# A change to a kernel

A Trainium2 kernel in Tile for eight cores. Each change is traced through the code before it is run; then its result is given, and at the end why.

## The inputs

From the reference program:

~~~python
kernel_name = 'mk_early_fusion_d1_tok_img768_r4_0e612b'
~~~

The reference program's inputs, by name, type and shape, before any split over the cores:

~~~text
x: bfloat16 [32, 3, 224, 224]
txt: bfloat16 [32, 77, 192]
L0_tok_W: bfloat16 [192, 3, 16, 16]
L0_tok_b: bfloat16 [192]
L0_attn_dw_w: bfloat16 [192, 1, 9]
L0_attn_pw_w: bfloat16 [12, 16, 16]
L0_attn_pw_b: bfloat16 [192]
L0_attn_ak_w: bfloat16 [12, 9, 16]
L0_attn_ak_b: bfloat16 [108]
L0_attn_pt_w: bfloat16 [192, 192]
L0_attn_pt_b: bfloat16 [192]
L0_ffn_Wg: bfloat16 [192, 8]
L0_ffn_W1: bfloat16 [8, 192, 1024]
L0_ffn_W2: bfloat16 [8, 512, 192]
~~~

## The kernel

This version passes the check below. Parts that the changes do not touch are left out, as marked.

~~~python
import numpy as np
import ml_dtypes
import concourse.bass as bass
import concourse.tile as tile
from concourse import mybir
from concourse.libnrt import PhysicalAddress
from concourse.replica_groups import get_dma_mask_from_physical
from concourse.libnrt import logical_to_physical_core_id
BF = mybir.dt.bfloat16
F32 = mybir.dt.float32
U32 = mybir.dt.uint32
I32 = mybir.dt.int32
ALU = mybir.AluOpType
ACTF = mybir.ActivationFunctionType
AX = mybir.AxisListType
NB = 4
L = 333
D = 192
T = 111
NT = 3
# ... lines 21 to 23 left out
E = 8
HF = 512
CAP = int(1.2 * 32 * L / E)
REG = 768
CH = 256
RW = 196
# ... lines 30 to 34 left out
def _hilbert(p):
    n = 1 << p
    pts = np.zeros((n * n, 2), dtype=np.int32)
    for d in range(n * n):
        t, x, y, s = d, 0, 0, 1
        while s < n:
# ... lines 41 to 53 left out
def _consts():
# ... lines 55 to 64 left out
            q = pts[l, 0] * 14 + pts[l, 1]
            pm[q % 98, q // 98, col] = 1
        else:
            pm[l - 256, 2, col] = 1
    c["pm"] = pm.reshape(98, 3 * 384)
    ut = np.zeros((128, 256), np.float32)
    for r in range(128):
        ut[r, r + 1:128] = 1
        ut[r, 128:256] = 1
    c["ut"] = ut
    m1 = np.zeros((128, 12), np.float32)
    m2 = np.zeros((64, 12), np.float32)
    for i in range(128):
        m1[i, i // 16] = 1
    for i in range(64):
        m2[i, 8 + i // 16] = 1
    mk = np.zeros((128, 36), np.float32)
    mk[:, 0:12] = m1
    mk[0:64, 12:24] = m2
    for i in range(108):
        mk[i, 24 + i // 9] = 1
    c["mk"] = mk
    val = np.zeros((128, 256), np.float32)
    val[0, 0:T] = 1
    val[0, 128:256] = 1
    c["val"] = val
    io = np.tile(np.arange(8, dtype=np.float32), (128, 1))
    z = np.zeros((128, 3 * 384), np.float32)
    z[0:98] = c["pm"]
    a = np.concatenate([si, mk, io], axis=1)
# ... lines 95 to 100 stand in the diff
    out = outs[0]
    V, A, G, P, S = nc.vector, nc.scalar, nc.gpsimd, nc.tensor, nc.sync
    ca_np, cb_np = _consts()
    dr_a = nc.inline_tensor(ca_np, name="cst_a")
    dr_b = nc.inline_tensor(cb_np, name="cst_b")
    msk = np.zeros((8, 128), np.float32)
    for r in range(8):
        msk[r, 0:r * 16] = 1
    dr_mask = nc.inline_tensor(msk, name="cst_rmask")
    tk = np.zeros((128, 2, NT, 2), np.int32)
    for p in range(2):
        for t in range(NT):
            for k in range(2):
                tk[:, p, t, k] = (p * L + 3 * np.arange(128) + t) * 2 + k
    dr_tk = nc.inline_tensor(tk.reshape(128, 12), name="cst_tk")
    er = np.tile(np.arange(8, dtype=np.float32) * REG, (128, 1))
    dr_er = nc.inline_tensor(er, name="cst_er")
    xd = [nc.dram_tensor(f"xd{q}", [E * REG, RW], BF) for q in range(2)]
    yd = [nc.dram_tensor(f"yd{q}", [2 * L * 2, 192], BF) for q in range(2)]
    import contextlib
# ... lines 121 to 130 stand in the diff
        RV = big[:].rearrange("p (r f) -> p r f", r=8)
        X = [big[:, b * 3136:(b + 1) * 3136].rearrange("p (h w) -> p h w", h=14) for b in range(NB)]
        Wn = big[:, 12544:14080].rearrange("p (c f) -> p c f", c=2)
        Wp = big[:, 14080:15616].rearrange("p (c j o) -> p c j o", c=2, j=8)
        WT = big[0:96, 16128:18176].rearrange("p (j o) -> p j o", j=8)
        xin = ins["x"]
        csa = ct("csa", [128, 152 + 36 + 8])
        A.dma_start(csa[:], dr_a[:])
        si, mk, io8 = csa[:, 0:152], csa[:, 152:188], csa[:, 188:196]
        ident = si[:, 8:136]
        wv = ins["L0_tok_W"].rearrange("o c y x -> o (c y x)")
        A.dma_start(Wn[:, 0, :], wv[0:128, :])
        A.dma_start(Wn[:, 1, :], wv[64:192, :])
        def load_x(b):
            for c in range(3):
                (S if b < 2 else A).dma_start(X[b][c * 16:c * 16 + 16], xin[b, c].rearrange("(ph py) w -> py ph w", py=16))
        def shift_x(b):
            flat = big[:, b * 3136:(b + 1) * 3136]
            S.dma_start(flat[48:96, 0:3128], flat[0:48, 8:3136])
        for b in range(NB):
            load_x(b)
        for b in range(NB):
            shift_x(b)
        csb = ct("csb", [128, 1152 + 256 + 256])
        S.dma_start(csb[:], dr_b[:])
        pm = csb[:, 0:1152].rearrange("p (a b) -> p a b", a=3)
        ut = csb[:, 1152:1408]
        val = csb[:, 1408:1664]
        txt = ct("txt", [77, NB, 192])
        S.dma_start(txt[:], ins["txt"].rearrange("b l d -> l b d"))
# ... lines 161 to 164 left out
        with nc.allow_non_contiguous_dma(reason="small"):
            G.dma_start(tokb[:, 0:1], tb[0:128])
            G.dma_start(tokb[:, 1:2], tb[64:192])
        tokbf = ct("tokbf", [128, 2], F32)
        V.tensor_copy(tokbf[:], tokb[:])
        pwn = ct("pwn", [128, 2, 16])
        pww = ins["L0_attn_pw_w"].rearrange("h o i -> (h o) i")
        G.dma_start(pwn[:, 0, :], pww[0:128])
        G.dma_start(pwn[0:64, 1, :], pww[128:192])
        dww = ct("dww", [128, 2, 9])
        dwi = ins["L0_attn_dw_w"].rearrange("d o k -> d (o k)")
        G.dma_start(dww[:, 0, :], dwi[0:128])
        G.dma_start(dww[0:64, 1, :], dwi[128:192])
        G.dma_start(dww[64:128, 1, :], dwi[128:192])
        dwf = ct("dwf", [128, 2, 9], F32)
        V.tensor_copy(dwf[:], dww[:])
        akn = ct("akn", [108, 16])
        G.dma_start(akn[:], ins["L0_attn_ak_w"].rearrange("h k i -> (h k) i"))
        ptn = ct("ptn", [128, 2, 192])
        A.dma_start(ptn[:, 0, :], ins["L0_attn_pt_w"][0:128])
        A.dma_start(ptn[0:64, 1, :], ins["L0_attn_pt_w"][128:192])
        with nc.allow_non_contiguous_dma(reason="small"):
            G.dma_start(pwb[:, 0:1], pb[0:128])
            G.dma_start(pwb[0:64, 1:2], pb[128:192])
            G.dma_start(pwb[64:128, 1:2], pb[128:192])
        pwbf = ct("pwbf", [128, 2], F32)
        V.tensor_copy(pwbf[:], pwb[:])
        akbr = ct("akbr", [1, 108])
        G.dma_start(akbr[:], ins["L0_attn_ak_b"].rearrange("(o a) -> o a", o=1))
        ptbr = ct("ptbr", [1, 192])
        G.dma_start(ptbr[:], ins["L0_attn_pt_b"].rearrange("(o a) -> o a", o=1))
        tkt = ct("tkt", [128, 2, NT, 2], I32)
        A.dma_start(tkt[:], dr_tk.rearrange("p (a t k) -> p a t k", a=2, t=NT))
        ert = ct("ert", [128, 8], F32)
        A.dma_start(ert[:], dr_er[:])
        rmask = ct("rmask", [1, 128], F32)
        S.dma_start(rmask[:], dr_mask[bass.ds(pid, 1), :])
        WG = ct("WG", [128, 2, 8])
        G.memset(WG[0:64, 1, :], 0.0)
        A.dma_start(WG[:, 0, :], ins["L0_ffn_Wg"][0:128])
        A.dma_start(WG[64:128, 1, :], ins["L0_ffn_Wg"][128:192])
        W1 = ct("W1", [128, E, 2, 1024])
        W2 = ct("W2", [128, E, 4, 192])
        for e in range(E):
            G.memset(W1[0:64, e, 1, :], 0.0)
# ... lines 210 to 221 stand in the diff
                          Wn.rearrange("p c (r s j) -> p c s j r", s=2, j=8)[:, :, s])
        for c in range(2):
            for h in range(2):
                tp = ptp.tile([128, 1024], BF, name="tp")
                for i in range(4):
                    P.transpose(tp[0:96, i * 128:(i + 1) * 128], Wp[:, c, 4 * h + i, :], ident)
                A.copy(WT[:, 4 * h:4 * h + 4, c * 128:(c + 1) * 128], tp[0:96, 0:512].rearrange("p (j o) -> p j o", j=4))
        HB = [ct(f"HB{b}", [128, NT, 192]) for b in range(NB)]
        XT0 = [ct(f"XT0_{b}", [128, W]) for b in range(NB)]
        XT1 = [ct(f"XT1_{q}", [128, W]) for q in range(NB // 2)]
        XN = [ct(f"XN{b}", [128, NT, 256]) for b in range(NB)]
        H2 = [ct(f"H2_{b}", [128, NT, 192]) for b in range(NB)]
        XK = [ct(f"XK{b}", [128, NT, 2, RW]) for b in range(NB)]
        for t_ in (*XT0, *XT1):
            G.memset(t_[:, 0:4], 0.0)
            G.memset(t_[:, 388:W], 0.0)
        for t_ in XN:
            G.memset(t_[:, :, 192:256], 0.0)
        for b in range(NB):
            G.memset(XK[b][:, :, :, 194:196], 0.0)
            G.tensor_copy(XK[b][:, :, :, 192:194].bitcast(I32), tkt[:, b % 2].unsqueeze(3))
        OSB = ct("OSB", [128, NB, NT, 192])
        mh = ct("mh", [128, NT], F32)
        G.memset(mh[:], -0.5)
        TT = NB * NT
        OH = ct("OH", [128, TT, 16])
        WW = ct("WW", [128, TT, 2], F32)
# ... lines 249 to 264 stand in the diff
        def three():
            x0 = pmm.tile([128, 2, 256], F32, name="mm")
            x1 = pmm.tile([128, 2, 256], F32, name="mm")
            r = [x0[:, 0, 0:192], x0[:, 1, 0:192], x1[:, 0, 0:192]]
            return tuple(r) + (x0[:, :, 0:192],)
        def evac3(dst, src):
# ... lines 271 to 278 stand in the diff
                    P.matmul(yps[:, c * 196:(c + 1) * 196], lhsT=WT[:, j, c * 128:(c + 1) * 128], rhs=xv[:, j, :, :],
# ... lines 280 to 292 stand in the diff
                srcs.append((pm[0:77, 2, t * 128:t * 128 + 128], txt[:, b, :]))
# ... lines 294 to 300 stand in the diff
                tp = ptp.tile([128, 1024], BF, name="tp")
                for t in range(NT):
# ... lines 303 to 377 stand in the diff
                ca[key] = CA[(q, key)]
# ... lines 379 to 387 stand in the diff
                P.matmul(vps[t], lhsT=XT0[b][:, ls], rhs=PTW[:, 0, :], start=True, stop=False)
                P.matmul(vps[t], lhsT=XT1[q][:, ls], rhs=PTW[:, 1 + p, :], start=False, stop=False)
# ... lines 390 to 395 stand in the diff
                P.matmul(kv, lhsT=ca[p][:, t, :], rhs=AK[:, 0, :], start=True, stop=False)
# ... lines 397 to 415 stand in the diff
                    s, u = divmod(t + k - 4, 3)
                    P.matmul(sps[:, (k * 3 + u) * 12:(k * 3 + u) * 12 + 12], lhsT=si[:, 8 - s:136 - s], rhs=wt[:, t, k, :],
# ... lines 418 to 430 stand in the diff
                    P.matmul(aps[t], lhsT=si[:, 8 + s:136 + s], rhs=prs[u][:, k, :, :], start=(k == 0), stop=False)
# ... lines 432 to 463 stand in the diff
            mms = [(ut[0:T, 0:128], rep(b * NT + u, NT), 0) for u in range(NT)]
            mms += [(ident[0:T], rep(b * NT + u, NT - 1 - u), u + 1) for u in range(NT - 1)]
            if p:
                mms += [(ut[0:T, 128:256], rep((b - 1) * NT + u, NT), 0) for u in range(NT)]
# ... lines 468 to 495 stand in the diff
            xg = fk.tile([128, 2, 256], BF, name="xg")
# ... lines 497 to 504 stand in the diff
                        for c in range(2):
                            P.matmul(dst[:, i, :], lhsT=W1[:, e, c, off + j * 128:off + (j + 1) * 128],
                                     rhs=xg[:, c, :], start=(c == 0), stop=(c == 1))
# ... lines 508 to 514 stand in the diff
                             start=(j == 0), stop=(j == 3))
# ... lines 516 to 580 stand in the diff
        ov = out.rearrange("(r b) (p t) d -> b p r (t d)", b=NB, t=NT)
        def arms(engines):
            for arm in tc.SwitchCoreId(engines, n=256):
                me = arm.logical % 8
                l0 = arm.logical - me
# ... lines 586 to 593 stand in the diff
            for r in range(1, 8):
# ... lines 595 to 622 stand in the diff
~~~

## The check

Each version is built for the chip and then run in the instruction-level simulator with its race detector on. The run must end, and the outputs must be finite and agree with the reference within bounds. A version can fail by a data race, a semaphore race, a deadlock, NaN or inf, wrong values, a read of memory that it has not written, or a refusal by the build. The simulator fills memory that was never written with NaN and refuses most reads of bytes that still belong to an earlier tile. Tile gives a tile its slot at its first write; tiles of one tag take their slots in the order in which the code first writes them, while other ready work may be reordered; a deadlock over slots is found when the kernel is built.

## Change 1, to the kernel above

~~~diff
--- before.py
+++ after.py
@@ -95,6 +95,73 @@
     b2 = np.concatenate([z, ut, val], axis=1)
     return (np.ascontiguousarray(a).astype(ml_dtypes.bfloat16),
             np.ascontiguousarray(b2).astype(ml_dtypes.bfloat16))
+class Plan:
+    HOP = 0.2
+    def __init__(self, slots, limits):
+        self.limits = limits
+        self.free = {}
+        self.slots = {k: [0.0] * n for k, n in slots.items()}
+        self.done = {}
+        self.held = {}
+        self.rel = {}
+    def start(self, it):
+        if it["next"][0] == "acq":
+            tag = it["next"][1]
+            if self.held.get(tag, 0) >= self.limits[tag]:
+                return None
+            return max(it["t"], self.rel.get(tag, 0.0))
+        if it["next"][0] == "wait":
+            ks = it["next"][1]
+            if any(k not in self.done for k in ks):
+                return None
+            return max([it["t"]] + [self.done[k] for k in ks])
+        chain, slots = it["next"]
+        t = max(it["t"] + self.HOP, self.free.get(chain[0][0], 0.0))
+        for k, n in slots.items():
+            t = max(t, sorted(self.slots[k])[n - 1])
+        return t
+    def step(self, it):
+        t = self.start(it)
+        if it["next"][0] == "acq":
+            tag = it["next"][1]
+            self.held[tag] = self.held.get(tag, 0) + 1
+        elif it["next"][0] != "wait":
+            chain, slots = it["next"]
+            for e, c in chain:
+                t = max(t, self.free.get(e, 0.0)) + c
+                self.free[e] = t
+                t += self.HOP
+            for k, n in slots.items():
+                h = sorted(self.slots[k])
+                self.slots[k] = h[n:] + [t] * n
+        it["t"] = t
+        self.pull(it)
+    def pull(self, it):
+        while True:
+            it["next"] = next(it["g"], None)
+            if it["next"] is not None and it["next"][0] == "rel":
+                tag = it["next"][1]
+                self.held[tag] -= 1
+                self.rel[tag] = it["t"]
+                continue
+            if it["next"] is None or it["next"][0] != "done":
+                return
+            self.done[it["next"][1]] = it["t"] + (it["next"][2] if len(it["next"]) > 2 else 0.0)
+    def run(self, gens):
+        live = []
+        for pr, g in gens:
+            it = {"g": g, "t": 0.0, "pr": pr}
+            self.pull(it)
+            live.append(it)
+        while True:
+            live = [it for it in live if it["next"] is not None]
+            if not live:
+                return
+            c = [(self.start(it), it["pr"], i) for i, it in enumerate(live)]
+            c = [x for x in c if x[0] is not None]
+            t0 = min(x[0] for x in c)
+            i = min((x for x in c if x[0] <= t0 + 0.15), key=lambda x: (x[1], x[0]))[2]
+            self.step(live[i])
 def kernel(tc: tile.TileContext, ins: dict, outs: list) -> None:
     nc = tc.nc
     pid = nc.sync.partition_id()
@@ -121,10 +188,11 @@
     with contextlib.ExitStack() as es:
         cp = es.enter_context(tc.sbuf_pool(name="consts", bufs=1))
         wk = es.enter_context(tc.sbuf_pool(name="work", bufs=2))
+        sk = es.enter_context(tc.sbuf_pool(name="small", bufs=4))
         fk = es.enter_context(tc.sbuf_pool(name="ffn", bufs=3))
-        pmm = es.enter_context(tc.psum_pool(name="pmm", bufs=3))
+        pmm = es.enter_context(tc.psum_pool(name="pmm", bufs=4))
         ptp = es.enter_context(tc.psum_pool(name="ptp", bufs=2))
-        pff = es.enter_context(tc.psum_pool(name="pff", bufs=3))
+        pff = es.enter_context(tc.psum_pool(name="pff", bufs=2))
         def ct(name, shape, dt=BF):
             return cp.tile(shape, dt, name=name)
         big = ct("big", [128, 8 * NB * NT * 192])
@@ -210,12 +278,12 @@
             S.dma_start(W1[:, e, 0, :], ins["L0_ffn_W1"][e, 0:128, :])
             S.dma_start(W1[64:128, e, 1, :], ins["L0_ffn_W1"][e, 128:192, :])
             S.dma_start(W2[:, e, :, :], ins["L0_ffn_W2"][e].rearrange("(j p) d -> p j d", p=128))
-        xz = ct("xz", [128, 12, RW])
+        xz = ct("xz", [128, 6, RW])
         G.memset(xz[:], 0.0)
         G.memset(xz[:, :, 192:194].bitcast(I32), BIG)
         for q in range(2):
-            for i in range(4):
-                S.dma_start(xd[q][:, :].rearrange("(p i r) w -> i p (r w)", i=4, r=12)[i],
+            for i in range(8):
+                S.dma_start(xd[q][:, :].rearrange("(p i r) w -> i p (r w)", i=8, r=6)[i],
                             xz[:].rearrange("p r w -> p (r w)"))
         for s in range(2):
             V.tensor_copy(Wp[:, :, :, 48 * s:48 * s + 48],
@@ -249,16 +317,18 @@
         PS = ct("PS", [128, TT, 16], F32)
         DS = ct("DS", [128, TT, 2], U32)
         def layernorm(src, out_, nm):
-            st = wk.tile([128, NT, 6], F32, name="st" + nm)
-            mv = wk.tile([128, NT, 2], F32, name="mv" + nm)
+            yield [("DVE", 1.1), ("POOL", 0.85)], {}
+            st = sk.tile([128, NT, 6], F32, name="st" + nm)
+            mv = sk.tile([128, NT, 2], F32, name="mv" + nm)
             for t in range(NT):
                 V.bn_stats(st[:, t, :], src[:, t, :])
                 V.bn_aggr(mv[:, t, :], st[:, t, :])
-            rs = wk.tile([128, NT], F32, name="rs" + nm)
-            rv = wk.tile([128, NT], F32, name="rv" + nm)
+            rs = sk.tile([128, NT], F32, name="rs" + nm)
+            rv = sk.tile([128, NT], F32, name="rv" + nm)
             V.tensor_scalar(rv[:], mv[:, :, 1], 1e-5, None, ALU.add)
             G.tensor_tensor(rs[:], rv[:], mh[:], ALU.pow)
-            nb = wk.tile([128, NT], F32, name="nb" + nm)
+            yield [("DVE", 0.1), ("ACT", 1.3)], {}
+            nb = sk.tile([128, NT], F32, name="nb" + nm)
             V.scalar_tensor_tensor(nb[:], mv[:, :, 0], -1.0, rs[:], ALU.mult, ALU.mult)
             for t in range(NT):
                 A.activation(out_(t), src[:, t, :], ACTF.Identity, bias=nb[:, t:t + 1], scale=rs[:, t:t + 1])
@@ -271,8 +341,9 @@
             A.copy(dst[:, 0:2], src[3])
             A.copy(dst[:, 2], src[2])
         def front(b):
-            yT = wk.tile([128, 2, 196], BF, name="yT")
-            yps = pmm.tile([128, 512], F32, name="mm")
+            yT = sk.tile([128, 2, 196], BF, name="yT")
+            yield [("PE", 2.6), ("ACT", 0.6)], {"ff": 1}
+            yps = pff.tile([128, 512], F32, name="ff")
             xv = X[b][0:96].rearrange("p h (w j) -> p j h w", j=16)
             for c in range(2):
                 for j in range(8):
@@ -280,13 +351,15 @@
                              start=(j == 0), stop=(j == 7))
             for c in range(2):
                 A.activation(yT[:, c, :], yps[:, c * 196:(c + 1) * 196], ACTF.Identity, bias=tokbf[:, c:c + 1])
+            yield [("PE", 0.45), ("DVE", 0.3)], {"tp": 1}
             tp = ptp.tile([128, 1024], BF, name="tp")
             tpv = tp[0:98, 0:384].rearrange("p (a d) -> p a d", a=2)
             for a in range(2):
                 P.transpose(tpv[:, a, 0:128], yT[:, 0, a * 98:(a + 1) * 98], ident)
                 P.transpose(tpv[:, a, 64:192], yT[:, 1, a * 98:(a + 1) * 98], ident)
-            yb = wk.tile([98, 2, 192], BF, name="yb")
+            yb = sk.tile([98, 2, 192], BF, name="yb")
             V.tensor_copy(yb[:], tpv)
+            yield [("PE", 1.5), ("ACT", 0.6)], {"mm": 2}
             hps = three()
             for t in range(NT):
                 srcs = [(pm[0:98, a, t * 128:t * 128 + 128], yb[:, a, :]) for a in range(2)]
@@ -294,7 +367,8 @@
                 for i, (l_, r_) in enumerate(srcs):
                     P.matmul(hps[t], lhsT=l_, rhs=r_, start=(i == 0), stop=(i == len(srcs) - 1))
             evac3(HB[b], hps)
-            layernorm(HB[b], lambda t: XN[b][:, t, 0:192], "1")
+            yield from layernorm(HB[b], lambda t: XN[b][:, t, 0:192], "1")
+            yield [("PE", 0.35), ("ACT", 0.75)], {"tp": 2}
             lo = 64 if b % 2 else 128
             qq = 64 * (b % 2)
             for src, dst, r0, r1 in ((0, XT0[b], 0, 128), (lo, XT1[b // 2], qq, qq + 64)):
@@ -303,75 +377,81 @@
                     P.transpose(tp[:, t * 128:t * 128 + 128], XN[b][:, t, src:src + 128], ident)
                 A.copy(dst[r0:r1, 4:388].rearrange("c (p t) -> c t p", t=NT),
                        tp[r0:r1, 0:384].rearrange("c (t p) -> c t p", t=NT))
-        front(0)
-        front(1)
-        bdT = ct("bdT", [128, 2, 192])
-        V.tensor_tensor(bdT[:, 0, :].rearrange("p (h i) -> p h i", i=16),
-                        mk[:, 0:12].unsqueeze(2).to_broadcast([128, 12, 16]),
-                        pwn[:, 0, :].unsqueeze(1).to_broadcast([128, 12, 16]), ALU.mult)
-        V.tensor_tensor(bdT[0:64, 1, :].rearrange("p (h i) -> p h i", i=16),
-                        mk[0:64, 12:24].unsqueeze(2).to_broadcast([64, 12, 16]),
-                        pwn[0:64, 1, :].unsqueeze(1).to_broadcast([64, 12, 16]), ALU.mult)
-        bd = ct("bd", [128, 2, 128])
-        G.memset(bd[:], 0.0)
-        tp = ptp.tile([128, 1024], BF, name="tp")
-        P.transpose(tp[:, 0:128], bdT[:, 0, 0:128], ident)
-        V.tensor_copy(bd[:, 0, :], tp[:, 0:128])
-        for p in range(2):
+            yield "done", f"front{b}"
+        CW = ct("CW", [128, 9, 2, 128])
+        AK = ct("AK", [128, 3, 108])
+        AKB = ct("AKB", [128, 108])
+        PTW = ct("PTW", [128, 3, 192])
+        PTB = ct("PTB", [128, 192])
+        def prep():
+            yield [("DVE", 0.6), ("PE", 0.5), ("DVE", 0.4)], {"tp": 2}
+            bdT = ct("bdT", [128, 2, 192])
+            V.tensor_tensor(bdT[:, 0, :].rearrange("p (h i) -> p h i", i=16),
+                            mk[:, 0:12].unsqueeze(2).to_broadcast([128, 12, 16]),
+                            pwn[:, 0, :].unsqueeze(1).to_broadcast([128, 12, 16]), ALU.mult)
+            V.tensor_tensor(bdT[0:64, 1, :].rearrange("p (h i) -> p h i", i=16),
+                            mk[0:64, 12:24].unsqueeze(2).to_broadcast([64, 12, 16]),
+                            pwn[0:64, 1, :].unsqueeze(1).to_broadcast([64, 12, 16]), ALU.mult)
+            bd = ct("bd", [128, 2, 128])
+            G.memset(bd[:], 0.0)
             tp = ptp.tile([128, 1024], BF, name="tp")
-            P.transpose(tp[64 * p:64 * p + 64, 0:64], bdT[0:64, 1, 128:192], ident[0:64, 0:64])
-            V.tensor_copy(bd[64 * p:64 * p + 64, 1, 64 * p:64 * p + 64], tp[64 * p:64 * p + 64, 0:64])
-        CW = ct("CW", [128, 9, 2, 128])
-        for k in range(9):
-            for c in range(2):
-                V.tensor_scalar(CW[:, k, c, :], bd[:, c, :], dwf[:, c, k:k + 1], None, ALU.mult)
-        akT = ct("akT", [108, 192])
-        V.tensor_tensor(akT[:].rearrange("p (h i) -> p h i", i=16),
-                        mk[0:108, 24:36].unsqueeze(2).to_broadcast([108, 12, 16]),
-                        akn[:].unsqueeze(1).to_broadcast([108, 12, 16]), ALU.mult)
-        AK = ct("AK", [128, 3, 108])
-        G.memset(AK[:], 0.0)
-        tp = ptp.tile([128, 1024], BF, name="tp")
-        P.transpose(tp[:, 0:108], akT[:, 0:128], ident[0:108, 0:108])
-        V.tensor_copy(AK[:, 0, :].rearrange("p (k h) -> p k h", h=12),
-                      tp[:, 0:108].rearrange("p (h k) -> p k h", k=9))
-        for p in range(2):
+            P.transpose(tp[:, 0:128], bdT[:, 0, 0:128], ident)
+            V.tensor_copy(bd[:, 0, :], tp[:, 0:128])
+            for p in range(2):
+                tp = ptp.tile([128, 1024], BF, name="tp")
+                P.transpose(tp[64 * p:64 * p + 64, 0:64], bdT[0:64, 1, 128:192], ident[0:64, 0:64])
+                V.tensor_copy(bd[64 * p:64 * p + 64, 1, 64 * p:64 * p + 64], tp[64 * p:64 * p + 64, 0:64])
+            yield [("DVE", 3.0)], {}
+            for k in range(9):
+                for c in range(2):
+                    V.tensor_scalar(CW[:, k, c, :], bd[:, c, :], dwf[:, c, k:k + 1], None, ALU.mult)
+            yield [("PE", 0.8), ("DVE", 1.2)], {"tp": 2}
+            akT = ct("akT", [108, 192])
+            V.tensor_tensor(akT[:].rearrange("p (h i) -> p h i", i=16),
+                            mk[0:108, 24:36].unsqueeze(2).to_broadcast([108, 12, 16]),
+                            akn[:].unsqueeze(1).to_broadcast([108, 12, 16]), ALU.mult)
+            G.memset(AK[:], 0.0)
             tp = ptp.tile([128, 1024], BF, name="tp")
-            P.transpose(tp[64 * p:64 * p + 64, 0:108], akT[:, 128:192], ident[0:108, 0:108])
-            V.tensor_copy(AK[64 * p:64 * p + 64, 1 + p, :].rearrange("p (k h) -> p k h", h=12),
-                          tp[64 * p:64 * p + 64, 0:108].rearrange("p (h k) -> p k h", k=9))
-        AKB = ct("AKB", [128, 108])
-        G.memset(AKB[:], 0.0)
-        V.tensor_copy(AKB[0:1, :].rearrange("p (k h) -> p k h", h=12),
-                      akbr[:].rearrange("p (h k) -> p k h", k=9))
-        PTW = ct("PTW", [128, 3, 192])
-        G.memset(PTW[:], 0.0)
-        tp = ptp.tile([128, 1024], BF, name="tp")
-        P.transpose(tp[:, 0:128], ptn[:, 0, 0:128], ident)
-        P.transpose(tp[:, 128:192], ptn[0:64, 1, 0:128], ident[0:64, 0:64])
-        V.tensor_copy(PTW[:, 0, :].rearrange("p (d h) -> p d h", h=12),
-                      tp[:, 0:192].rearrange("p (h d) -> p d h", d=16))
-        for p in range(2):
+            P.transpose(tp[:, 0:108], akT[:, 0:128], ident[0:108, 0:108])
+            V.tensor_copy(AK[:, 0, :].rearrange("p (k h) -> p k h", h=12),
+                          tp[:, 0:108].rearrange("p (h k) -> p k h", k=9))
+            for p in range(2):
+                tp = ptp.tile([128, 1024], BF, name="tp")
+                P.transpose(tp[64 * p:64 * p + 64, 0:108], akT[:, 128:192], ident[0:108, 0:108])
+                V.tensor_copy(AK[64 * p:64 * p + 64, 1 + p, :].rearrange("p (k h) -> p k h", h=12),
+                              tp[64 * p:64 * p + 64, 0:108].rearrange("p (h k) -> p k h", k=9))
+            G.memset(AKB[:], 0.0)
+            V.tensor_copy(AKB[0:1, :].rearrange("p (k h) -> p k h", h=12),
+                          akbr[:].rearrange("p (h k) -> p k h", k=9))
+            yield [("PE", 1.0), ("DVE", 1.2)], {"tp": 2}
+            G.memset(PTW[:], 0.0)
             tp = ptp.tile([128, 1024], BF, name="tp")
-            P.transpose(tp[64 * p:64 * p + 64, 0:128], ptn[:, 0, 128:192], ident)
-            P.transpose(tp[64 * p:64 * p + 64, 128:192], ptn[0:64, 1, 128:192], ident[0:64, 0:64])
-            V.tensor_copy(PTW[64 * p:64 * p + 64, 1 + p, :].rearrange("p (d h) -> p d h", h=12),
-                          tp[64 * p:64 * p + 64, 0:192].rearrange("p (h d) -> p d h", d=16))
-        PTB = ct("PTB", [128, 192])
-        G.memset(PTB[:], 0.0)
-        V.tensor_copy(PTB[0:1, :].rearrange("p (d h) -> p d h", h=12),
-                      ptbr[:].rearrange("p (h d) -> p d h", d=16))
-        front(2)
-        front(3)
+            P.transpose(tp[:, 0:128], ptn[:, 0, 0:128], ident)
+            P.transpose(tp[:, 128:192], ptn[0:64, 1, 0:128], ident[0:64, 0:64])
+            V.tensor_copy(PTW[:, 0, :].rearrange("p (d h) -> p d h", h=12),
+                          tp[:, 0:192].rearrange("p (h d) -> p d h", d=16))
+            for p in range(2):
+                tp = ptp.tile([128, 1024], BF, name="tp")
+                P.transpose(tp[64 * p:64 * p + 64, 0:128], ptn[:, 0, 128:192], ident)
+                P.transpose(tp[64 * p:64 * p + 64, 128:192], ptn[0:64, 1, 128:192], ident[0:64, 0:64])
+                V.tensor_copy(PTW[64 * p:64 * p + 64, 1 + p, :].rearrange("p (d h) -> p d h", h=12),
+                              tp[64 * p:64 * p + 64, 0:192].rearrange("p (h d) -> p d h", d=16))
+            G.memset(PTB[:], 0.0)
+            V.tensor_copy(PTB[0:1, :].rearrange("p (d h) -> p d h", h=12),
+                          ptbr[:].rearrange("p (h d) -> p d h", d=16))
+            yield "done", "prep"
         CA = {}
         for q in range(2):
             for key in range(3):
                 CA[(q, key)] = ct(f"CA{q}{key}", [128, NT, 128])
                 G.memset(CA[(q, key)][:, :, T:128], 0.0)
+        ca_ = {}
         def conv(q):
-            ca = {}
+            ca = ca_[q] = {}
+            yield "wait", [f"front{2 * q}", f"front{2 * q + 1}", "prep"]
             for key, xt in (((0, XT0[2 * q])), ((1, XT0[2 * q + 1])), ((2, XT1[q]))):
-                cps = pmm.tile([128, 512], F32, name="mm")
+                yield [("PE", 1.3), ("DVE", 0.5)], {"ff": 1}
+                cps = pff.tile([128, 512], F32, name="ff")
                 c = 1 if key == 2 else 0
                 for k in range(9):
                     P.matmul(cps[:, 0:333], lhsT=CW[:, k, c, :], rhs=xt[:, k:k + 333], start=(k == 0), stop=(k == 8))
@@ -379,9 +459,13 @@
                 V.scalar_tensor_tensor(ca[key][:, :, 0:T].rearrange("c t p -> c p t"),
                                        cps[:, 0:333].rearrange("c (p t) -> c p t", t=NT), pwbf[:, c:c + 1],
                                        xt[:, 4:337].rearrange("c (p t) -> c p t", t=NT), ALU.add, ALU.mult)
-            return ca
-        def attn(b, ca):
+            yield "done", f"conv{q}"
+        def attn(b):
             q, p = b // 2, b % 2
+            yield "wait", [f"conv{q}"]
+            ca = ca_[q]
+            yield "acq", "img"
+            yield [("PE", 0.8), ("ACT", 0.6)], {"mm": 2}
             vps = three()
             for t in range(NT):
                 ls = slice(4 + t, 4 + t + 382, 3)
@@ -390,6 +474,7 @@
                 P.matmul(vps[t], lhsT=val[:, 0:128], rhs=PTB[:], start=False, stop=True)
             vs = wk.tile([128, NT, 192], BF, name="vs")
             evac3(vs, vps)
+            yield [("PE", 0.45), ("DVE", 0.85), ("ACT", 0.36)], {"mm": 1}
             kps = pmm.tile([128, 512], F32, name="mm")
             for t in range(NT):
                 kv = kps[:, t * 108:(t + 1) * 108]
@@ -397,19 +482,21 @@
                 P.matmul(kv, lhsT=ca[2][:, t, :], rhs=AK[:, 1 + p, :], start=False, stop=False)
                 P.matmul(kv, lhsT=val[:, 128:256], rhs=AKB[:], start=False, stop=True)
             kview = kps[:, 0:324].rearrange("p (t k h) -> p t k h", k=9, h=12)
-            mx = wk.tile([128, NT, 12], F32, name="mx")
+            mx = sk.tile([128, NT, 12], F32, name="mx")
             V.tensor_reduce(mx[:], kps[:, 0:324].rearrange("p (t k h) -> p t h k", k=9, h=12), AX.X, ALU.max)
             ks = wk.tile([128, NT, 9, 12], F32, name="ks")
             V.tensor_tensor(ks[:], kview, mx[:].unsqueeze(2).to_broadcast([128, NT, 9, 12]), ALU.subtract)
             ex = wk.tile([128, NT, 9, 12], BF, name="ex")
             A.activation(ex[:], ks[:], ACTF.Exp)
-            sm = wk.tile([128, NT, 12], F32, name="sm")
+            yield [("DVE", 0.95)], {}
+            sm = sk.tile([128, NT, 12], F32, name="sm")
             V.tensor_reduce(sm[:], ex[:].rearrange("p t k h -> p t h k"), AX.X, ALU.add)
-            rc = wk.tile([128, NT, 12], BF, name="rc")
+            rc = sk.tile([128, NT, 12], BF, name="rc")
             with nc.allow_low_precision(reason="softmax weights are bf16"):
                 V.reciprocal(rc[:], sm[:])
             wt = wk.tile([128, NT, 9, 12], BF, name="wt")
             V.tensor_tensor(wt[:], ex[:], rc[:].unsqueeze(2).to_broadcast([128, NT, 9, 12]), ALU.mult)
+            yield [("PE", 0.65), ("ACT", 0.35)], {"mm": 1}
             sps = pmm.tile([128, 512], F32, name="mm")
             for k in range(9):
                 for t in range(NT):
@@ -418,13 +505,15 @@
                              start=True, stop=True)
             ws = wk.tile([128, 9, NT, 12], BF, name="ws")
             A.copy(ws[:], sps[:, 0:324].rearrange("p (k t h) -> p k t h", k=9, t=NT))
-            aps = three()
             prs = []
             for u in range(NT):
+                yield [("DVE", 0.97)], {}
                 pr = wk.tile([128, 9, 16, 12], BF, name=f"pr{u}")
                 V.tensor_tensor(pr[:], vs[:, u, :].rearrange("p (d h) -> p d h", h=12).unsqueeze(1).to_broadcast([128, 9, 16, 12]),
                                 ws[:, :, u, :].unsqueeze(2).to_broadcast([128, 9, 16, 12]), ALU.mult)
                 prs.append(pr)
+            yield [("PE", 2.7), ("ACT", 0.6)], {"mm": 2}
+            aps = three()
             for t in range(NT):
                 for k in range(9):
                     s, u = divmod(t + k - 4, 3)
@@ -432,32 +521,37 @@
                 P.matmul(aps[t], lhsT=ident, rhs=HB[b][:, t, :].rearrange("p (h d) -> p d h", d=16), start=False, stop=True)
             A.copy(H2[b][:, 0:2].rearrange("p t (h d) -> p t d h", d=16), aps[3].rearrange("p t (d h) -> p t d h", h=12))
             A.copy(H2[b][:, 2].rearrange("p (h d) -> p d h", d=16), aps[2].rearrange("p (d h) -> p d h", h=12))
-            layernorm(H2[b], lambda t: XK[b][:, t, 0, 0:192], "2")
+            yield "rel", "img"
+            yield from layernorm(H2[b], lambda t: XK[b][:, t, 0, 0:192], "2")
+            yield [("DVE", 0.25)], {}
             V.tensor_copy(XK[b][:, :, 1, 0:192], XK[b][:, :, 0, 0:192])
-            x2 = wk.tile([128, 2, NT, 128], BF, name="x2")
+            yield [("PE", 0.4), ("ACT", 0.75)], {"tp": 2}
+            x2 = sk.tile([128, 2, NT, 128], BF, name="x2")
             for c in range(2):
                 tp = ptp.tile([128, 1024], BF, name="tp")
                 for t in range(NT):
                     P.transpose(tp[:, t * 128:t * 128 + 128], XK[b][:, t, 0, c * 64:c * 64 + 128], ident)
                 A.copy(x2[:, c, :, :], tp[:, 0:384].rearrange("p (t n) -> p t n", t=NT))
+            yield [("PE", 0.2), ("DVE", 1.1)], {"mm": 1}
             lps = pmm.tile([128, 512], F32, name="mm")
             for t in range(NT):
                 for c in range(2):
                     P.matmul(lps[:, t * 8:t * 8 + 8], lhsT=x2[:, c, t, :], rhs=WG[:, c, :], start=(c == 0), stop=(c == 1))
-            lg = wk.tile([128, NT, 8], F32, name="lg")
+            lg = sk.tile([128, NT, 8], F32, name="lg")
             V.tensor_copy(lg[:], lps[:, 0:24].rearrange("p (t e) -> p t e", t=NT))
-            m8 = wk.tile([128, NT, 8], F32, name="m8")
-            i8 = wk.tile([128, NT, 8], U32, name="i8")
+            m8 = sk.tile([128, NT, 8], F32, name="m8")
+            i8 = sk.tile([128, NT, 8], U32, name="i8")
             for t in range(NT):
                 V.max(m8[:, t, :], lg[:, t, :])
                 V.max_index(i8[:, t, :], m8[:, t, :], lg[:, t, :])
             ts = slice(b * NT, (b + 1) * NT)
-            fi = wk.tile([128, NT, 2], F32, name="fi")
+            fi = sk.tile([128, NT, 2], F32, name="fi")
             V.tensor_copy(fi[:], i8[:, :, 0:2])
             oh = OH[:, ts, :].rearrange("p t (k e) -> p t k e", k=2)
             V.tensor_tensor(oh, fi[:].unsqueeze(3).to_broadcast([128, NT, 2, 8]),
                             io8.unsqueeze(1).unsqueeze(1).to_broadcast([128, NT, 2, 8]), ALU.is_equal)
             V.tensor_tensor(WW[:, ts, 0], m8[:, :, 1], m8[:, :, 0], ALU.subtract)
+            yield [("PE", 0.25), ("DVE", 0.65)], {"mm": 1}
             pps = pmm.tile([128, 512], F32, name="mm")
             def rep(tt, n):
                 return OH[0:T, tt, :].unsqueeze(1).to_broadcast([T, n, 16])
@@ -468,28 +562,35 @@
             for i, (l_, r_, t0) in enumerate(mms):
                 P.matmul(pps[:, t0 * 16:48], lhsT=l_, rhs=r_, start=(i == 0), stop=(i == len(mms) - 1))
             V.tensor_copy(PS[:, ts, :], pps[:, 0:48].rearrange("p (t f) -> p t f", t=NT))
-            sp = wk.tile([128, NT, 8], F32, name="sp")
+            sp = sk.tile([128, NT, 8], F32, name="sp")
             V.tensor_tensor(sp[:], PS[:, ts, 0:8], PS[:, ts, 8:16], ALU.add)
             V.tensor_tensor(sp[:], sp[:], ert[:].unsqueeze(1).to_broadcast([128, NT, 8]), ALU.add)
-            sq = wk.tile([128, NT, 2, 8], F32, name="sq")
+            sq = sk.tile([128, NT, 2, 8], F32, name="sq")
             V.tensor_tensor(sq[:], oh, sp[:].unsqueeze(2).to_broadcast([128, NT, 2, 8]), ALU.mult)
-            sd = wk.tile([128, NT, 2], F32, name="sd")
+            sd = sk.tile([128, NT, 2], F32, name="sd")
             V.tensor_reduce(sd[:], sq[:], AX.X, ALU.add)
             V.tensor_copy(DS[:, ts, :], sd[:])
+            yield "done", f"route{b}"
             for t in range(NT):
                 for k in range(2):
+                    yield [("POOL", 0.95)], {}
                     i_ = G.indirect_dma_start(
                         xd[q][:, :], bass.IndirectOffsetOnAxis(ap=DS[0:T, b * NT + t, k:k + 1], axis=0),
                         XK[b][0:T, t, k, :], None)
                     tc.declare_no_dep(i_.ins, group=f"xd{q}", reason="slots are distinct")
                     tc.add_to_no_dep_group(f"xd{q}", i_.ins)
+            yield "done", f"disp{b}", 2.0
         def expert(q, e):
+            yield "wait", [f"disp{2 * q}", f"disp{2 * q + 1}"]
+            yield "acq", "exp"
+            yield [("SP", 0.6)], {}
             xs = fk.tile([128, 2, RW], BF, name="xs")
             S.dma_start(xs[:], xd[q][e * REG:e * REG + CH, :].rearrange("(p c) w -> p c w", c=2))
-            ps2 = [(pff, "ff"), (pmm, "mm") if q else (pff, "ff"), (ptp, "tp") if q else (pff, "ff")]
-            def pt(i, dt=F32):
-                return ps2[i][0].tile([128, 2, 512 if dt == BF else 256], dt, name=ps2[i][1])
-            tx = pt(2, BF)
+            def pt(pool, nm, dt=F32):
+                return pool.tile([128, 2, 512 if dt == BF else 256], dt, name=nm)
+            yield [("SP", 2.3)], {}
+            yield [("PE", 0.35), ("ACT", 0.5)], {"tp": 1}
+            tx = pt(ptp, "tp", BF)
             for c in range(2):
                 for h in range(2):
                     P.transpose(tx[:, h, c * 128:(c + 1) * 128], xs[:, c, h * 64:h * 64 + 128], ident)
@@ -497,8 +598,9 @@
             A.copy(xg[:], tx[:, :, 0:256])
             act = fk.tile([128, 4, 256], BF, name="act")
             for j2 in range(2):
-                gp = pt(0)
-                hp = pt(1)
+                yield [("PE", 1.07), ("ACT", 0.5), ("DVE", 0.6)], {"ff": 1, "mm": 1}
+                gp = pt(pff, "ff")
+                hp = pt(pmm, "mm")
                 for dst, off in ((gp, 512), (hp, 0)):
                     for i in range(2):
                         j = 2 * j2 + i
@@ -508,7 +610,8 @@
                 sl = fk.tile([128, 2, 256], BF, name="sl")
                 A.activation(sl[:], gp[:], ACTF.Silu)
                 V.tensor_tensor(act[:, 2 * j2:2 * j2 + 2, :], hp[:], sl[:], ALU.mult)
-            yp = pt(0)
+            yield [("PE", 0.85), ("DVE", 0.47)], {"mm": 1}
+            yp = pt(pmm, "mm")
             for c in range(2):
                 for j in range(4):
                     P.matmul(yp[:, c, 0:192], lhsT=act[:, j, c * 128:(c + 1) * 128], rhs=W2[:, e, j, :],
@@ -516,65 +619,75 @@
             ys = fk.tile([128, 2, 192], BF, name="ys")
             V.tensor_copy(ys[:], yp[:, :, 0:192])
             for c in range(2):
+                yield [("POOL", 0.95)], {}
                 i_ = G.indirect_dma_start(
                     yd[q][:, :], bass.IndirectOffsetOnAxis(ap=xs[:, c, 192:194].bitcast(U32), axis=0),
                     ys[:, c, :], None, oob_is_err=False)
                 tc.declare_no_dep(i_.ins, group=f"yd{q}", reason="rows are distinct")
                 tc.add_to_no_dep_group(f"yd{q}", i_.ins)
-        for q in range(2):
-            ca = conv(q)
-            for p in range(2):
-                attn(2 * q + p, ca)
-        for e in range(E):
-            expert(0, e)
-        cps_ = pmm.tile([128, 512], F32, name="mm")
-        for t in range(TT):
-            n = T
-            h0 = 16 * (t // 6)
-            P.matmul(cps_[:, h0:h0 + 16], lhsT=ut[0:n, 128:256], rhs=OH[0:n, t, :], start=(t % 6 == 0), stop=(t % 6 == 5))
-        ch = ct("ch", [128, 2, 16], F32)
-        V.tensor_copy(ch[:], cps_[:, 0:32].rearrange("p (a f) -> p a f", a=2))
-        cnt = ct("cnt", [1, 16], F32)
-        V.tensor_tensor(cnt[:], ch[0:1, 0, :], ch[0:1, 1, :], ALU.add)
-        every = ct("every", [1, 8, 16], F32)
-        cc = es.enter_context(tc.collective(replica_groups=[list(range(8))], shared_outs=[every[:], RV], sems=4))
-        inc = cc.remote_dma_broadcast_einops(every[:], cnt[:], remote_sem=cc.sems[3], repeat="R p f -> S p R f")
-        cc.wait_inc(cc.sems[3], inc, acquire=[every[:]])
-        em = ct("em", [1, 8, 16], F32)
-        V.tensor_tensor(em[:], every[:], rmask[:].rearrange("p (r f) -> p r f", r=8), ALU.mult)
-        bs = ct("bs", [1, 16], F32)
-        V.tensor_reduce(bs[:], em[:].rearrange("p r f -> p f r"), AX.X, ALU.add)
-        onef = ct("onef", [1, 128], F32)
-        G.memset(onef[:], 1.0)
-        bps = pmm.tile([128, 512], F32, name="mm")
-        P.matmul(bps[:, 0:16], lhsT=onef[:], rhs=bs[:], start=True, stop=True)
-        base = ct("base", [128, 2, 16], F32)
-        V.tensor_copy(base[:, 0, :], bps[:, 0:16])
-        V.tensor_tensor(base[:, 1, :], base[:, 0, :], ch[:, 0, :], ALU.add)
-        pos = ct("pos", [128, TT, 16], F32)
-        V.tensor_tensor(pos[:].rearrange("p (a t) f -> p a t f", a=2), PS[:].rearrange("p (a t) f -> p a t f", a=2),
-                        base[:].unsqueeze(2).to_broadcast([128, 2, 6, 16]), ALU.add)
-        V.tensor_tensor(pos[:], pos[:], OH[:], ALU.mult)
-        kp = ct("kp", [128, TT, 2], F32)
-        V.tensor_reduce(kp[:], pos[:].rearrange("p t (k e) -> p t k e", k=2), AX.X, ALU.add)
-        V.tensor_scalar(kp[:], kp[:], float(CAP), None, ALU.is_lt)
-        ed = ct("ed", [128, TT], F32)
-        A.activation(ed[:], WW[:, :, 0], ACTF.Exp)
-        dn = ct("dn", [128, TT], F32)
-        V.tensor_scalar(dn[:], ed[:], 1.0, None, ALU.add)
-        V.reciprocal(dn[:], dn[:])
+            yield "rel", "exp"
+            yield "done", f"exp{q}{e}", 2.0
         WE = ct("WE", [128, TT, 2], F32)
-        V.tensor_tensor(WE[:, :, 1], ed[:], dn[:], ALU.mult)
-        V.tensor_copy(WE[:, :, 0], dn[:])
-        V.tensor_tensor(WE[:], WE[:], kp[:], ALU.mult)
+        def capacity():
+            yield "wait", [f"route{b}" for b in range(NB)]
+            yield [("PE", 0.4), ("DVE", 0.2)], {"mm": 1}
+            cps_ = pmm.tile([128, 512], F32, name="mm")
+            for t in range(TT):
+                n = T
+                h0 = 16 * (t // 6)
+                P.matmul(cps_[:, h0:h0 + 16], lhsT=ut[0:n, 128:256], rhs=OH[0:n, t, :], start=(t % 6 == 0), stop=(t % 6 == 5))
+            ch = ct("ch", [128, 2, 16], F32)
+            V.tensor_copy(ch[:], cps_[:, 0:32].rearrange("p (a f) -> p a f", a=2))
+            cnt = ct("cnt", [1, 16], F32)
+            V.tensor_tensor(cnt[:], ch[0:1, 0, :], ch[0:1, 1, :], ALU.add)
+            every = ct("every", [1, 8, 16], F32)
+            yield "wait", ["disp3"]
+            yield [("POOL", 6.0)], {}
+            cc = ccs[0] = es.enter_context(tc.collective(replica_groups=[list(range(8))], shared_outs=[every[:], RV], sems=4))
+            inc = cc.remote_dma_broadcast_einops(every[:], cnt[:], remote_sem=cc.sems[3], repeat="R p f -> S p R f")
+            cc.wait_inc(cc.sems[3], inc, acquire=[every[:]])
+            yield [("DVE", 0.3)], {}
+            em = ct("em", [1, 8, 16], F32)
+            V.tensor_tensor(em[:], every[:], rmask[:].rearrange("p (r f) -> p r f", r=8), ALU.mult)
+            bs = ct("bs", [1, 16], F32)
+            V.tensor_reduce(bs[:], em[:].rearrange("p r f -> p f r"), AX.X, ALU.add)
+            onef = ct("onef", [1, 128], F32)
+            G.memset(onef[:], 1.0)
+            yield [("PE", 0.1), ("DVE", 1.3)], {"mm": 1}
+            bps = pmm.tile([128, 512], F32, name="mm")
+            P.matmul(bps[:, 0:16], lhsT=onef[:], rhs=bs[:], start=True, stop=True)
+            base = ct("base", [128, 2, 16], F32)
+            V.tensor_copy(base[:, 0, :], bps[:, 0:16])
+            V.tensor_tensor(base[:, 1, :], base[:, 0, :], ch[:, 0, :], ALU.add)
+            pos = ct("pos", [128, TT, 16], F32)
+            V.tensor_tensor(pos[:].rearrange("p (a t) f -> p a t f", a=2), PS[:].rearrange("p (a t) f -> p a t f", a=2),
+                            base[:].unsqueeze(2).to_broadcast([128, 2, 6, 16]), ALU.add)
+            V.tensor_tensor(pos[:], pos[:], OH[:], ALU.mult)
+            kp = ct("kp", [128, TT, 2], F32)
+            V.tensor_reduce(kp[:], pos[:].rearrange("p t (k e) -> p t k e", k=2), AX.X, ALU.add)
+            V.tensor_scalar(kp[:], kp[:], float(CAP), None, ALU.is_lt)
+            yield [("ACT", 2.8), ("DVE", 0.5)], {}
+            ed = ct("ed", [128, TT], F32)
+            A.activation(ed[:], WW[:, :, 0], ACTF.Exp)
+            dn = ct("dn", [128, TT], F32)
+            V.tensor_scalar(dn[:], ed[:], 1.0, None, ALU.add)
+            V.reciprocal(dn[:], dn[:])
+            V.tensor_tensor(WE[:, :, 1], ed[:], dn[:], ALU.mult)
+            V.tensor_copy(WE[:, :, 0], dn[:])
+            V.tensor_tensor(WE[:], WE[:], kp[:], ALU.mult)
+            yield "done", "cap"
+        ccs = {}
         def combine(b):
             q, p = b // 2, b % 2
+            yield "wait", ["cap"] + [f"exp{q}{e}" for e in range(E)]
+            yield [("SP", 3.0)], {}
             yy = wk.tile([128, NT, 2, 192], BF, name="yy")
             A.dma_start(yy[0:T].rearrange("p t k d -> p (t k d)"),
                         yd[q][p * 2 * L:(p + 1) * 2 * L, :].rearrange("(p r) d -> p (r d)", p=T))
             for t in range(NT):
                 n = T
                 tt = b * NT + t
+                yield [("DVE", 0.55)], {}
                 ac = wk.tile([128, 192], F32, name="ac")
                 V.scalar_tensor_tensor(ac[0:n], yy[0:n, t, 0, :], WE[0:n, tt, 0:1], H2[b][0:n, t, :], ALU.mult, ALU.add)
                 V.scalar_tensor_tensor(OSB[0:n, b, t, :], yy[0:n, t, 1, :], WE[0:n, tt, 1:2], ac[0:n], ALU.mult, ALU.add)
@@ -586,8 +699,8 @@
                 yield arm, me, [logical_to_physical_core_id(l0 + r, arm.node_id_4) for r in range(8)]
         def send(arm, me, phys, sem, b0, b1):
             pa = PhysicalAddress.from_phys(phys[0], node_id=arm.node_id_4)
-            cc.remote_dma(RV[0:T, me, b0 * 576:b1 * 576], OSB[0:T, b0:b1].rearrange("p b t d -> p (b t d)"),
-                          remote_sem=cc.sems[sem], pid=pa.pnc, routing_id=pa.rid,
+            ccs[0].remote_dma(RV[0:T, me, b0 * 576:b1 * 576], OSB[0:T, b0:b1].rearrange("p b t d -> p (b t d)"),
+                          remote_sem=ccs[0].sems[sem], pid=pa.pnc, routing_id=pa.rid,
                           dma_engine_mask=get_dma_mask_from_physical(phys[me], phys[0]))
         def store(phys, sem, b0, b1):
             tot = 0
@@ -595,28 +708,34 @@
                 tot += bin(get_dma_mask_from_physical(phys[r], phys[0])).count("1")
             for b in range(b0, b1):
                 S.dma_start(ov[b, :, 0], OSB[0:T, b].rearrange("p t d -> p (t d)"))
-            cc.wait_inc(cc.sems[sem], tot, acquire=[RV[:, :, b0 * 576:b1 * 576]])
+            ccs[0].wait_inc(ccs[0].sems[sem], tot, acquire=[RV[:, :, b0 * 576:b1 * 576]])
             for b in range(b0, b1):
                 S.dma_start(ov[b, :, 1:8], RV[0:T, 1:8, b * 576:(b + 1) * 576])
         Pool, SP = mybir.EngineType.Pool, mybir.EngineType.SP
-        combine(0)
-        combine(1)
-        for e in range(6):
-            expert(1, e)
-        for arm, me, phys in arms([Pool]):
+        def stream(*gens):
+            for g in gens:
+                yield from g
+        ET = mybir.EngineType
+        plan = Plan({"mm": 4, "tp": 2, "ff": 2}, {"img": 2, "exp": 3})
+        with tc.manual_schedule(engines={ET.PE, ET.Activation, ET.DVE, ET.Pool}):
+            plan.run([(0, front(0)), (1, front(1)), (2, prep()), (3, front(2)), (4, front(3)),
+                      (5, conv(0)), (6, attn(0)), (7, attn(1)), (8, conv(1)), (9, attn(2)), (10, attn(3)),
+                      (11, stream(*[expert(0, e) for e in range(0, E, 3)])),
+                      (12, stream(*[expert(0, e) for e in range(1, E, 3)])),
+                      (13, stream(*[expert(0, e) for e in range(2, E, 3)])),
+                      (14, capacity()),
+                      (15, stream(*[expert(1, e) for e in range(0, E, 3)])),
+                      (16, stream(*[expert(1, e) for e in range(1, E, 3)])),
+                      (17, stream(*[expert(1, e) for e in range(2, E, 3)])),
+                      (18, stream(combine(0), combine(1))),
+                      (19, stream(combine(2), combine(3)))])
+        for arm, me, phys in arms([Pool, SP]):
             if me:
                 send(arm, me, phys, 0, 0, 2)
-            else:
-                cc.wait_entry_barrier(synchronizes=[RV])
-        for e in range(6, 8):
-            expert(1, e)
-        for b in (2, 3):
-            combine(b)
-        for arm, me, phys in arms([Pool, SP]):
-            if me:
                 send(arm, me, phys, 1, 2, 3)
                 send(arm, me, phys, 2, 3, 4)
             else:
+                ccs[0].wait_entry_barrier(synchronizes=[RV])
                 store(phys, 0, 0, 2)
                 store(phys, 1, 2, 3)
                 store(phys, 2, 3, 4)
~~~

### Trace

1. Hunks, in order.
 - `Plan` is added: host-side Python that emits no instruction.
 - Pools: `sk` (bufs=4) is new, `pmm` goes 3→4, `pff` 3→2, `ptp` stays 2.
 - `xz` goes from 12 to 6 rows, with 8 fills instead of 4.
 - `layernorm`, `front`, the weight preparation, `conv`, `attn`, `expert`, the capacity block and `combine` become generators. Small tiles move from `wk` to `sk`; `yps` and `cps` move to tag "ff"; expert PSUM tags are fixed.
 - The collective is created inside `capacity` and kept in `ccs[0]`.
 - The tail runs everything under `tc.manual_schedule` for PE, Activation, DVE and Pool, then one `arms([Pool, SP])` with all sends, the entry barrier and the stores.

2. PSUM space. Tags "mm" 4, "tp" 2 and "ff" 2 take 8 banks. Each tile is 2 KiB: `[128, 512]` F32, `[128, 2, 256]` F32, `[128, 1024]` BF or `tx` at 2·512·2 bytes. The Trainium skill's PSUM page gives 8 banks of 2 KiB, so the old 3+2+3 and the new 4+2+2 both fill it exactly.

3. SBUF space. `sk` holds `yT` 784, `yb` 768, `x2` 1536 and about 1.5 KiB of small tiles, so two more copies add about 9 KiB; `xz` falls by 2352 bytes. Large printed constants: `big` 36864, W1 32768, W2 12288, XK 9408, XN 6144, HB, H2, OSB, CW and CA about 4608 each, the rest about 15 KB, near 135 KB. `wk` is about 36 KB, `fk` 5648·3 = 16944, `sk` about 18 KB. The sum is near 206 KB, roughly 201 KiB against about 208 KiB usable: room remains on the printed sizes.

4. Zero fill. `(p i r)` with i=8, r=6, p=128 is 6144 rows, equal to `E * REG`; each source row is 6·196 elements and matches. All of `xd` is still written before dispatch.

5. Does the planner itself run? Work items have a list as `next[0]`, so comparison with "acq" or "wait" is false and `chain, slots` unpacks. `pull` executes the code after a yield up to the next, so a segment is emitted when its item is stepped. `done` takes two or three fields. Every waited key is produced: `front0..3`, `prep`, `conv0/1`, `route0..3`, `disp0..3`, `exp{q}{e}`, `cap`. Each holder of "img" or "exp" has passed its wait before acquiring, so it reaches its `rel`; the candidate list never becomes empty.

6. In-order engines and slots: can a tile be requested while all slots of its tag belong to tiles whose remaining accesses come later? Take PSUM first. `yps`, `tp`, `hps`, `kps`, `sps`, `aps`, `lps`, `pps`, `gp/hp`, `yp`, `cps_` and `bps` are each written and evacuated between two yields. In `prep` the third `tp` needs the first, whose `V.tensor_copy` was emitted before. No PSUM tile lives over a yield.

7. `wk` at bufs=2: `vs`, `ex`, `wt`, `ws` and `pr0..2` do live over yields. They lie between `"acq", "img"` (limit 2) and `"rel", "img"`, and their last reads, for `pr0..2` the `aps` matmuls, precede the release. The third attention emits its `vs` only after one holder has emitted all its reads. `yy` belongs to the two combine streams, so two are live; `ac` stays inside one segment.

8. `sk` at bufs=4: `st1`, `yT`, `yb` and the like are made once per front, four in all; `st2`, `mx`, `sm`, `x2`, `lg`, `m8`, `i8`, `fi`, `sp`, `sq` and `sd` once per attention, four in all. No slot is reused at all.

9. `fk` at bufs=3: `xs` is read last by the scatter offsets and `ys` by the scatter itself, both before `"rel", "exp"`, limit 3. The fourth `xs` follows a release, so at most two others have unemitted accesses. `sl` sits inside one segment. Even if a later expert overtakes another by the 0.15 window, a slot with all accesses emitted exists.

10. Reads across generators. `conv` waits for both fronts and `prep`; `attn` waits for `conv`, covering `HB`, `XT0/1`, `PTW`, `PTB`, `AK`, `AKB`. `CA` padding is cleared before the plan runs. `expert` waits for both dispatches of its q; `combine` waits for its eight experts and `cap`, so `WE` and `yd[q]` are written earlier in trace order.

11. One read has no wait: with p=1, `rep((b - 1) * NT + u, NT)` reads `OH` of the previous image. Could attn(1) emit its `pps` segment before attn(0) wrote `OH`? Both have identical chains. At the first wait and the acquire the starts are equal and priority 6 beats 7. If attn(0) steps a stage first, `free` only grows, so its end time is no later. At an equal stage its start is no later, and whenever attn(1) is in the 0.15 window attn(0) is too, with lower priority. So attn(1) never overtakes. For images 2 and 3 the third "img" place goes to 9 before 10 by the same rule, and neither can pass the other. `OH` of b-1 is emitted first.

12. Dispatch: scatters of images 0 and 1 may interleave in the `xd0` group, but `pps` for p=1 adds the counts of p=0, so slots stay distinct. The reading `S.dma_start(xs...)` comes after all twelve scatters of its q.

13. Collective: `every` and `RV` are shared. `RV` is `big`, last read by the front matmuls, which `route` implies were emitted. The broadcast precedes its own wait on every core, so peers do not wait in a circle. On Pool it follows `disp3`; expert scatters behind it only wait. The ACT queue's `yy` load waits on scatters whose ACT and DVE producers were emitted earlier.

14. Tail: all `OSB` writes precede the arms. Core 0 still executes `wait_entry_barrier` before any `wait_inc` on sems 0, 1 and 2, and each store of `RV` follows its own wait. Sends use the same ranges 0:2, 2:3, 3:4, each on its own semaphore. The block of `combine` between two sends is gone, but no wait went with it.

15. New operands: no GpSimd instruction touches PSUM, evacuations stay on ACT and DVE, matmul outputs stay within a bank. `allow_low_precision` encloses only the reciprocal, with no yield inside.

16. The riskiest new access is the unguarded `OH` read of the previous image, closed by the priority rule in `min(..., key=lambda x: (x[1], x[0]))` with identical chains. Slot cycles are closed by the limits `{"img": 2, "exp": 3}`. What remains is how the builder treats a collective opened inside the manual schedule, which no printed line decides. The forecast is a pass.

Verdict before the run: it passes the check (chance of passing: 77 in 100).

### Result

The version was refused by the build.

~~~text
ValueError: Not enough space for pool "ffn" with 16.59375 kb per partition, max_allocated=0 in MemoryType.SB. There was 14.3125 kb per partition left
Pool allocated at kernel.py:219
~~~

## Trying a fix

The message sets the whole need of pool "ffn", 16.59375 kb, against the 14.3125 kb left: 2336 bytes short. The need recounts as `xs` 784, padded to 800, `xg` 1024, `act` 2048, `sl` 1024 and `ys` 768, together 5664, times `bufs=3`. The change set this off with `sk` at `bufs=4`. Its tiles take 4608 bytes per copy after padding, 1536 of them `x2`; two more copies than in `wk` add 9216 bytes, while `xz` gives back only 2352. Step 3's estimated total left room that is not there. A repair must free 2336 bytes without a slot cycle. `x2` returned to `wk` frees 3072, but it lives over a yield after `"rel", "img"`, so no limit bounds its live copies; its writes and reads can share one planned segment.

~~~diff
--- before.py
+++ after.py
@@ -526,6 +526,6 @@
             yield [("DVE", 0.25)], {}
             V.tensor_copy(XK[b][:, :, 1, 0:192], XK[b][:, :, 0, 0:192])
-            yield [("PE", 0.4), ("ACT", 0.75)], {"tp": 2}
-            x2 = sk.tile([128, 2, NT, 128], BF, name="x2")
+            yield [("PE", 0.4), ("ACT", 0.75), ("PE", 0.2), ("DVE", 1.1)], {"tp": 2, "mm": 1}
+            x2 = wk.tile([128, 2, NT, 128], BF, name="x2")
             for c in range(2):
                 tp = ptp.tile([128, 1024], BF, name="tp")
@@ -533,5 +533,4 @@
                     P.transpose(tp[:, t * 128:t * 128 + 128], XK[b][:, t, 0, c * 64:c * 64 + 128], ident)
                 A.copy(x2[:, c, :, :], tp[:, 0:384].rearrange("p (t n) -> p t n", t=NT))
-            yield [("PE", 0.2), ("DVE", 1.1)], {"mm": 1}
             lps = pmm.tile([128, 512], F32, name="mm")
             for t in range(NT):
~~~

Moving `x2` frees 4·1536 − 2·1536 = 3072 bytes, so 17.3125 kb face the needed 16.59375 and 736 bytes remain. Each `x2` is now written and fully read inside one segment, so two slots cannot form a cycle, and `Plan.step` accepts a four-link chain with two slot kinds. Both streams keep identical chains, as step 11 needs. The remaining risks are SBUF needs of the collective beyond 736 bytes, and a fault in the manual schedule that the refusal hid. Chance of passing: 73 in 100.

The patched version passed the check.

The run confirms that freeing 3072 bytes lets every pool be placed; the patched version was not run on a chip. The patch cures the fault for the check. `xz` "gives back only 2352" is false: padded, it gives back 2336. It gives up the four `x2` copies and the planner's freedom to place other segments between the copies and the logits. `yT` and `yb` in `wk`, with their segments joined, would free 3136.

## Why change 1 failed

The rule comes from the build's refusal and the Trainium skill's SBUF page: all SBUF pools open together share each partition, about 208 KiB of it usable on trn2, and every such pool must be placed whole. Before the change these small tiles stood in `wk` at `bufs=2`. The net growth is 6880 bytes, so that version had 4544 bytes spare. The tiles of "ffn" did not grow.

On a chip. The build refuses this version, so no program exists and nothing reaches a chip.

The trace in hindsight. Step 3 visited the place and went wrong. It priced the growth of `sk` (9 KiB), `wk` and `fk` well, but put the constants "near 135 KB", with "about 15 KB" for everything unlisted. That remainder was never added up.

The constants it lists give 120512 bytes. The unlisted ones come to about 23.4 KB: `csb` 3328, `XT0` and `XT1` about 4800, `xz` 2368, `pos`, `every`, `em`, `onef`, `txt`, `PTW` and others. The definition of `W` is not printed; each such tile is likely 800 bytes, judging by `388:W`. The constants are then about 144 KB and the total about 210 KiB, over 208.

"room remains on the printed sizes" was therefore false. An estimate 7 KiB below the limit, with a rounded remainder inside it, could not carry that claim. The step also took the saving of `xz` unpadded, as 2352. Step 16 carried the error on: it left only the collective open and forecast a pass, while the space of step 3 was not settled. The patched version passed with the collective still opened inside the manual schedule.

To carry over. When a change enlarges an SBUF pool, by more `bufs` or by more or larger tiles, add, over all SBUF pools open together, `bufs` times the largest tile of each tag in padded bytes, small constants included, and compare with about 208 KiB.
